# A change to a kernel

A Trainium2 kernel in Tile. Each change is traced through the code before it is run; then its result is given, and at the end why.

## The inputs

From the reference program:

~~~python
kernel_name = 'mk_conv_preact_d2_conv_nchw64_e1c7c7'
def setup_inputs(seed: int = 0):
    np.random.seed(seed)
    _w = jnp.asarray
    def _rec_inputs():
        import jax
        import jax.numpy as jnp
        _gk = jax.random.key(seed)
        x = -0.0006537 + 1.001 * jax.random.normal(jax.random.fold_in(_gk, 1), (4, 64, 96, 96), jnp.float32)
        return x
    x = _rec_inputs()
    def _L0_conv_setup():
        import jax, jax.numpy as jnp
        import numpy as np
        key = jax.random.key(seed)
        ks = jax.random.split(key, 10)
        B, C, H, W = (4, 64, 96, 96)
        C8 = C // 8
        R = C // 16
        s = 0.05
        return {'x': jax.random.normal(ks[0], (B, C, H, W), dtype=jnp.float32), 'wq': jax.random.normal(ks[1], (C8, C), dtype=jnp.float32) * s, 'bq': jnp.zeros((C8,), dtype=jnp.float32), 'wk': jax.random.normal(ks[2], (C8, C), dtype=jnp.float32) * s, 'bk': jnp.zeros((C8,), dtype=jnp.float32), 'wv': jax.random.normal(ks[3], (C, C), dtype=jnp.float32) * s, 'bv': jnp.zeros((C,), dtype=jnp.float32), 'ca_w1': jax.random.normal(ks[4], (R, C), dtype=jnp.float32) * s, 'ca_w2': jax.random.normal(ks[5], (C, R), dtype=jnp.float32) * s}
    _L0_conv_all = _L0_conv_setup()
    _L0_conv_in = {k: v for k, v in _L0_conv_all.items() if k in ('wq', 'bq', 'wk', 'bk', 'wv', 'bv', 'ca_w1', 'ca_w2', )}
    del _L0_conv_all
    def _L1_conv_setup():
        import jax, jax.numpy as jnp
        import numpy as np
        key = jax.random.key(seed)
        ks = jax.random.split(key, 5)
        B, C_in, C_out, H, W, k = (16, 64, 64, 256, 256, 16)
        scale = 1.0 / (C_in * C_out)
        return {'u': jax.random.normal(ks[0], (B, C_in, H, W), dtype=jnp.float32), 'W_pos_re': scale * jax.random.normal(ks[1], (C_in, C_out, k, k), dtype=jnp.float32), 'W_pos_im': scale * jax.random.normal(ks[2], (C_in, C_out, k, k), dtype=jnp.float32), 'W_neg_re': scale * jax.random.normal(ks[3], (C_in, C_out, k, k), dtype=jnp.float32), 'W_neg_im': scale * jax.random.normal(ks[4], (C_in, C_out, k, k), dtype=jnp.float32)}
    _L1_conv_all = _L1_conv_setup()
    _L1_conv_in = {k: v for k, v in _L1_conv_all.items() if k in ('W_pos_re', 'W_pos_im', 'W_neg_re', 'W_neg_im', )}
    del _L1_conv_all
    return {
        "x": x,
        "L0_conv_wq": _L0_conv_in["wq"],
        "L0_conv_bq": _L0_conv_in["bq"],
        "L0_conv_wk": _L0_conv_in["wk"],
        "L0_conv_bk": _L0_conv_in["bk"],
        "L0_conv_wv": _L0_conv_in["wv"],
        "L0_conv_bv": _L0_conv_in["bv"],
        "L0_conv_ca_w1": _L0_conv_in["ca_w1"],
        "L0_conv_ca_w2": _L0_conv_in["ca_w2"],
        "L1_conv_W_pos_re": _L1_conv_in["W_pos_re"],
        "L1_conv_W_pos_im": _L1_conv_in["W_pos_im"],
        "L1_conv_W_neg_re": _L1_conv_in["W_neg_re"],
        "L1_conv_W_neg_im": _L1_conv_in["W_neg_im"],
    }
~~~

## The kernel

This version passes the check below. Parts that the changes do not touch are left out, as marked.

~~~python
from contextlib import ExitStack
import concourse.bass as bass
import concourse.tile as tile
from concourse import mybir
from concourse._compat import with_exitstack
F32 = mybir.dt.float32
F32R = mybir.dt.float32r
AF = mybir.ActivationFunctionType
ALU = mybir.AluOpType
AX = mybir.AxisListType
PSUM = bass.MemoryType.PSUM
P = 128
B, C, H, W = 4, 64, 96, 96
N = H * W
NPAIR = B // 2
C8 = C // 8
R = C // 16
KW = 16
KH = 32
NB = 512
NBLK = N // NB
NCH = N // P
TILES = 2 * NCH
SIZE, HEAD = 7, 3
DIRECT = 7
AHEAD = 6 * SIZE
ALL = NPAIR * NBLK * TILES
ENGINES = {mybir.EngineType.PE, mybir.EngineType.Activation, mybir.EngineType.DVE}
LAG = 8
SIDE = 4
U = KH * KW * 4
UPAD = 4 * SIDE
STRIP = 8 * W
SQ = 32
NSQ = H // SQ
NSTRIP = N // STRIP
ADDED = (6, 8, 10)
GN_EPS = 1e-5
QK = 4 * C8
FIRST = {"wq": P, "wk": P, "wv": P + QK, "pav": P, "bq": 1, "bk": 1, "low": 2, "nhalf": 1,
         "bv": P, "bqk": QK}
SECOND = {"w1": 2 * R, "w2": P, "ident": P, "fw": 2 * KW, "fh": 4 * KH, "gh": 2 * H, "gw": 4 * W}
PLACE, _at = {}, 0
for _name, _n in {**FIRST, **SECOND}.items():
    PLACE[_name] = slice(_at, _at + _n)
    _at += _n
NCONST = _at
NFIRST = sum(FIRST.values())
NSLOT = 6
NLATE = 3 * NSQ * P
@with_exitstack
def tile_kernel(ctx: ExitStack, tc: tile.TileContext, x, cst, late, spec, out):
# ... lines 53 to 55 left out
    const = ctx.enter_context(tc.tile_pool(name="const", bufs=1))
    xpool = ctx.enter_context(tc.tile_pool(name="xpool", bufs=1))
    small = ctx.enter_context(tc.tile_pool(name="small", bufs=2))
    dram = ctx.enter_context(tc.tile_pool(name="dram", bufs=1, space=bass.MemoryType.DRAM))
    cs = const.tile([P, NCONST], F32, tag="cs", name="cs")
    xs = []
    for p in range(NPAIR):
        xt = xpool.tile([P, N], F32, tag=f"x{p}", name=f"x{p}")
        for s in range(9):
            cols = bass.ts(s, N // 9)
            queue = nc.scalar if p == 0 and s % 2 else nc.sync
            queue.dma_start(xt[:, cols], xf[bass.ts(p, P), cols])
        if p == 0:
# ... lines 69 to 71 left out
    vT = xpool.tile([P, NCH, P], F32, tag="vT", name="vT")
    def named(name, rows=P):
        return cs[:rows, PLACE[name]]
    pav, nhalf, low_sb, ident = named("pav"), named("nhalf"), named("low"), named("ident")
    turn = [0]
    def evacuate(dst, src):
        turn[0] ^= 1
        if turn[0]:
            nc.vector.tensor_copy(dst, src)
        else:
            nc.scalar.copy(dst, src)
    def group_stats(stats, bank, name):
        mv = small.tile([P, 2], F32, tag=f"mv_{name}", name=f"mv_{name}", bufs=1)
        mr = small.tile([P, 2], F32, tag=f"mr_{name}", name=f"mr_{name}")
        t = small.tile([P, 1], F32, tag="t", name=f"t_{name}")
        def first():
            nc.vector.bn_aggr(mv, stats.rearrange("p s k -> p (s k)"))
        def second():
            pm = bank(f"pm_{name}")
            nc.tensor.matmul(pm[:, 0:1], pav, mv[:, 0:1], start=True, stop=True)
            nc.vector.tensor_copy(mr[:, 0:1], pm[:, 0:1])
            d = small.tile([P, 1], F32, tag="d", name=f"d_{name}")
            nc.vector.tensor_tensor(d, mv[:, 0:1], mr[:, 0:1], ALU.subtract)
            nc.vector.scalar_tensor_tensor(t, d, d, mv[:, 1:2], ALU.mult, ALU.add)
        def third():
            pv = bank(f"pv_{name}")
            last = nc.tensor.matmul(pv[:, 0:1], pav, t, start=True, stop=True)
            ve = small.tile([P, 1], F32, tag="ve", name=f"ve_{name}")
            nc.vector.tensor_scalar(ve, pv[:, 0:1], GN_EPS, None, ALU.add)
            nc.gpsimd.tensor_tensor(mr[:, 1:2], ve, nhalf, ALU.pow)
            return last
        return mr, [first, second, third], mv
    def normalize(dst, src, mr):
        nc.vector.tensor_scalar(dst, src, mr[:, 0:1], mr[:, 1:2], ALU.subtract, ALU.mult)
    class Layer1:
        def __init__(self, p, gate, bank, move, queues):
            self.p, self.gate, self.bank, self.move, self.queues = p, gate, bank, move, queues
            self.vd = dram.tile([KH, 32, KW * C], F32, tag=f"vd{p}", name=f"vd_{p}")
            self.vt = None
        def combine(self, s, old):
            cols = bass.ts(s, STRIP)
            nc.vector.scalar_tensor_tensor(xs[self.p][:, cols], xs[self.p][:, cols], self.gate,
                                           old, ALU.mult, ALU.add)
        def spread(self, mr):
            p = self.p
            self.rs = small.tile([P, 3, 2], F32, tag="rs", name=f"rs_{p}")
# ... lines 118 to 124 left out
            m = small.tile([P, 2], F32, tag="m", name=f"m_{p}")
# ... lines 126 to 129 left out
        def constant_mode(self):
            for part in range(2):
                rows = bass.ts(part, C)
                at = self.ut[rows, 2 * part:2 * part + 2]
                nc.vector.tensor_tensor(at, at, self.rs[rows, 2, :], ALU.add)
# ... lines 135 to 176 left out
    class Hidden(Layer1):
        def __init__(self, p, gate, bank, move, work):
            super().__init__(p, gate, bank, move, (nc.sync,) * 3)
            self.work = work
            self.stats = small.tile([P, 2 * NSTRIP, 6], F32, tag="stats1", name=f"stats1_{p}")
            self.olds, self.xts, self.ah = {}, {}, None
            self.xd = dram.tile([NSTRIP, P, STRIP], F32, tag=f"xd{p}", name=f"xd_{p}")
            self.ad = dram.tile([H, 2 * KW, P], F32, tag=f"ad{p}", name=f"ad_{p}")
            self.zd = dram.tile([H, 2 * KW, 2, C], F32, tag=f"zd{p}", name=f"zd_{p}")
        def more_room(self):
            room = self.work.tile([P, 2 * KW * P], F32, tag="ah", name=f"room_{self.p}")
            rooms = [room[:, bass.ts(i, KW * C)] for i in range(4)]
            self.wts = (self.wts + rooms[:3]) * (KH // 8)
            self.place_of_vt = lambda: rooms[3]
        def fetch(self, s):
            p = self.p
            self.olds[s] = self.work.tile([P, STRIP], F32, tag="old", bufs=2, name=f"old_{p}_{s}")
            nc.sync.dma_start(self.olds[s], xf[bass.ts(p, P), bass.ts(s, STRIP)])
        def result(self, s, x1d):
            cols, old = bass.ts(s, STRIP), self.olds[s]
            if s + 1 < NSTRIP:
                self.fetch(s + 1)
            self.combine(s, old)
            nc.sync.dma_start(x1d[:, cols], xs[self.p][:, cols])
            nc.vector.transpose(old, xs[self.p][:, cols])
            nc.sync.dma_start(self.xd[s], old)
            for i in (2 * s, 2 * s + 1):
                nc.vector.bn_stats(self.stats[:, i, :], xs[self.p][:, bass.ts(i, STRIP // 2)])
        def turned(self, s):
            self.xts[s] = self.work.tile([W, STRIP // W * P], F32, tag="xT", bufs=2,
                                         name=f"xT_{self.p}_{s}")
            for n in range(NSQ):
                nc.sync.dma_start(
                    self.xts[s][bass.ts(n, SQ), :].rearrange("w (h k c) -> w h k c", k=4, c=SQ),
                    self.xd[s].rearrange("(k w) (h n c) -> n w h k c", k=4, n=NSQ, c=SQ)[n])
        def stats_steps(self):
            mr, steps, _ = group_stats(self.stats, self.bank, f"l1_{self.p}")
            return steps + [lambda: self.spread(mr)]
        def along_w(self, m):
# ... lines 216 to 220 left out
            ae = self.work.tile([P, NB], F32, tag="ae", bufs=2, name=f"ae_{self.p}_{m}")
            self.move(ae, pa)
            if self.ah is None:
                self.ah = self.work.tile([P, 2 * KW * P], F32, tag="ah", name=f"ah_{self.p}")
# ... lines 225 to 231 left out
        def along_h(self, b):
# ... lines 233 to 245 left out
            t = self.work.tile([P, NB], F32, tag="ae", bufs=2, name=f"t_{self.p}_{b}")
# ... lines 247 to 254 left out
        def weights(self, rows):
            for h in rows:
                nc.sync.dma_start(self.wts[h], spec[h])
        def back_h(self, e, half, b):
            first = e * KW + half * (KW // 2)
            ks, rows = slice(first, first + KW // 2), bass.ts(b, 2 * KH)
            pz = self.bank(f"pz_{self.p}_{b}_{e}_{half}")
            nc.tensor.matmul(pz[:H, :], named("gh")[rows, bass.ts(e, H)],
                             self.vt[rows, bass.ts(half, KW // 2 * C)], start=True, stop=True)
            zt = self.work.tile([P, NB], F32, tag="ae", bufs=2, name=f"zt_{self.p}_{b}_{first}")
            self.move(zt[:H, :], pz[:H, :])
            nc.sync.dma_start(self.zd[:, ks, b, :],
                                     zt[:H, :].rearrange("h (k o) -> h k o", o=C))
            if b == 1:
                for j in range(4):
                    nc.sync.dma_start(
                        self.z[32 * j + first:32 * j + first + KW // 2, :, :],
                        self.zd[j::4, ks, :, :].rearrange("h k b o -> k h (b o)"))
        def back_w(self, i, x1d):
            s = i // 2
            cols = bass.ts(s, STRIP)
            if i % 2 == 0:
                self.old = self.work.tile([P, STRIP], F32, tag="old", bufs=2,
                                          name=f"x1_{self.p}_{s}")
                nc.sync.dma_start(self.old, x1d[:, cols])
            py = self.bank(f"py_{self.p}_{i}")
            for b in range(2):
                nc.tensor.matmul(py[bass.ts(b, C), :4 * W], self.z[:, i, bass.ts(b, C)],
                                 named("gw"), start=True, stop=True)
            o = self.old[:, bass.ts(i % 2, 4 * W)]
            nc.vector.tensor_tensor(o, py[:, :4 * W], o, ALU.add)
            if i % 2:
                nc.sync.dma_start(outf[bass.ts(self.p, P), cols], self.old)
    with tc.tile_pool(name="work", bufs=1) as work, \
            tc.tile_pool(name="kv", bufs=1) as kvp, \
            tc.tile_pool(name="q", bufs=2) as qp, \
            tc.tile_pool(name="att", bufs=1) as attp, \
            tc.tile_pool(name="ps_s", bufs=1, space=PSUM) as ps_s:
        banks = ps_s.tile([P, 8, NB], F32, tag="banks", name="banks")
        spare = [0]
        at = attp.tile([P, 14, NB], F32, tag="at", name="at")
        kT = kvp.tile([P, NBLK, NB // 2], F32R, tag="kT", name="kT")
        split = [dram.tile([NBLK, QK, 3, NB], F32, tag=f"qk{p}", name=f"qk_{p}") for p in range(NPAIR)]
        def bank_a(name):
            return banks[:, spare[0], :]
        def halves(src, bias, name):
            shape = [P, src.shape[-1]]
            u = qp.tile(shape, F32, tag="turned", name=f"full_{name}")
            h = qp.tile(shape, F32R, tag="t", name=f"high_{name}", bufs=1)
            nc.vector.tensor_scalar(u, src, bias, None, ALU.add)
            nc.vector.tensor_copy(h, u)
            return u, h
        projected = [None]
        attended = [None]
        mark = [None]
        def low_or_high(dst, u, h, is_low):
            mark[0] = nc.vector.scalar_tensor_tensor(dst, h.bitcast(F32), is_low, u,
                                                     ALU.mult, ALU.add)
        def later(step):
            with tc.issue_after(mark[0].ins):
                step()
        def keys(p, s):
            pp = bank_a(f"pk_{p}_{s}")
            for e in range(2):
                cols = bass.ts(e, P // 2)
                projected[0] = nc.tensor.matmul(
                    pp[cols, :NB // 2], named("wk")[:, cols],
                    xs[p][:, bass.ts(2 * s + e, NB // 2)], start=True, stop=True)
            ku, kh = halves(pp[:, :NB // 2], named("bk"), f"k_{p}_{s}")
            low_or_high(kT[:, s, :], ku, kh, low_sb[:, 1:2])
        def values_of(p, s, width=P + QK):
            pp = banks[:, spare[0]:spare[0] + 2, :2 * width].rearrange(
                "p h (a m) -> p h a m", a=2)
            src = xs[p][:, bass.ts(s, NB)].rearrange("p (a m h) -> p a h m", a=2, h=2)
            for h in range(2):
                for a in range(2):
                    for e in range(2):
                        projected[0] = nc.tensor.matmul(
                            pp[bass.ts(e, P // 2), h, a, :], src[:, a, h, bass.ts(e, P // 2)],
                            named("wv")[:, :width], start=True, stop=True)
            def values():
                nc.vector.tensor_tensor(
                    vT[:, 4 * s:4 * s + 4, :].rearrange("p (h a) m -> p h a m", h=2),
                    pp[:, :, :, :P],
                    named("bv").unsqueeze(1).unsqueeze(1).to_broadcast([P, 2, 2, P]), ALU.add)
            if width == P:
                return values()
            u = qp.tile([P, 2, 2, QK], F32, tag="u", name=f"u_{p}_{s}", bufs=1)
            t = qp.tile([P, 3, 2, 2, QK], F32R, tag="t", name=f"t_{p}_{s}", bufs=1)
            nc.vector.tensor_tensor(
                u, pp[:, :, :, P:].rearrange("p h a m -> p a h m"),
                named("bqk").unsqueeze(1).unsqueeze(1).to_broadcast([P, 2, 2, QK]), ALU.add)
            values()
            of = u.rearrange("p a h (b t o) -> p t b (a h) o", b=2, t=2)
            pieces = [(of[:, 1, b].unsqueeze(3).to_broadcast([P, 4, C8, 2]),
                       t[:, b].rearrange("p a h (l o y) -> p l (a h) o y", l=2, y=2))
                      for b in range(2)]
            pieces += [(of[:, 0].rearrange("p b k o -> p k b o"),
                        t[:, 2].rearrange("p a h (b o l) -> p l (a h) b o", b=2, l=2))]
            for whole, to in pieces:
                nc.vector.tensor_copy(to[:, 0], whole)
                nc.vector.tensor_tensor(to[:, 1], whole, to[:, 0].bitcast(F32), ALU.subtract)
            turned = qp.tile([P, 3, 2, NB // 8], F32, tag="turned", name=f"turned_{p}_{s}")
            nc.vector.transpose(turned.rearrange("p k a (m h) -> p (k a) h m", h=2),
                                t.rearrange("p k a h m -> p (k a) h m").bitcast(F32))
            for g in range(4):
                nc.sync.dma_start(
                    split[p][s].rearrange("r k (a g m) -> g r (k a) m", a=2, g=4)[g],
                    turned[bass.ts(g, QK)].rearrange("r k a m -> r (k a) m"))
        def known_keys(p, s):
            for r in range(4):
                nc.gpsimd.dma_start(
                    kT[bass.ts(r, QK), s, :].bitcast(F32),
                    split[p][s][:, r % 2, bass.ts(r // 2, NB // 2)])
        def queries(p, n):
            q = qp.tile([P, NB], F32R, tag="q", name=f"q_{p}_{n}")
            for i in range(8):
                nc.sync.dma_start(
                    q[bass.ts(i, QK // 2), :].bitcast(F32),
                    split[p][n][bass.ts(i // 2 % 2, QK // 2), 2, :])
            return q
        def first_queries():
            pq = bank_a("pq_first")
            projected[0] = nc.tensor.matmul(pq, named("wq"), xs[0][:, :NB], start=True, stop=True)
            qu, qh = at[:, 12, :], at[:, 13, :].bitcast(F32R)
            nc.vector.tensor_scalar(qu, pq, named("bq"), None, ALU.add)
            nc.vector.tensor_copy(qh, qu)
            q = qp.tile([P, NB], F32R, tag="q", name="q_first")
            low_or_high(q, qu, qh, low_sb[:, 0:1])
            return q
        def energies(t):
            for i in range(total[t] - sizes[t], total[t]):
                r = 32 * (i % 4)
                nc.tensor.matmul(banks[:, bank_of(i), :],
                                 kT[r:r + 32, i % TILES // 8, :].rearrange(
                                     "r (m h) -> r h m", h=2)[:, i // 4 % 2],
                                 ask[i // TILES][r:r + 32, :], start=True, stop=True)
        def bank_of(i):
            return order[burst[i]][i - total[burst[i]] + sizes[burst[i]]]
        def parts(t):
            head = heads[t]
            for lo, part in ((0, order[t][:head]), (head, order[t][head:])):
                if part:
                    yield 7 * (t % 2) + lo, min(part), len(part)
        def place(i):
            of, bank, _ = next(p for p in parts(burst[i]) if p[1] <= bank_of(i) < p[1] + p[2])
            return of + bank_of(i) - bank
        def sigmoids(t):
            for of, bank, n in parts(t):
                nc.scalar.activation(at[:, of:of + n, :], banks[:, bank:bank + n, :], AF.Sigmoid)
        def values_times(t):
            h = done[t - 1] if t else 0
            while h < done[t]:
                n = 1 if h % 2 or h + 1 == done[t] else 2
                yield h // 2, slice(h % 2 * NB // 2, (h % 2 + n) * NB // 2)
                h += n
        def attend(items):
            for pair, cols in items:
                n, j = divmod(pair, NCH)
                acc = banks[:, 7 - n % 2 * 7, :]
                for b in range(2):
                    half = slice(b * C, (b + 1) * C)
                    attended[0] = nc.tensor.matmul(
                        acc[half, cols], vT[:, j, half], at[:, place(2 * pair + b), cols],
                        start=(j == 0), stop=(j == NCH - 1 and cols.stop == NB))
                if j == NCH - 1 and cols.stop == NB:
                    p, m = divmod(n, NBLK)
                    blk = xs[p][:, bass.ts(m, NB)]
                    nc.vector.scalar_tensor_tensor(blk, acc, 1.0, blk, ALU.mult, ALU.add,
                                                   accum_out=sums[p][:, m:m + 1])
                    mark[0] = nc.vector.tensor_reduce(maxs[p][:, m:m + 1], blk, AX.X, ALU.max)
        def stats_of(p):
            stats = small.tile([P, NBLK, 6], F32, tag="stats", name=f"stats0_{p}")
            mr, steps, mv = group_stats(stats, bank_a, f"l0_{p}")
            each = [lambda s=s: nc.vector.bn_stats(stats[:, s, :], xs[p][:, bass.ts(s, NB)])
                    for s in range(NBLK)]
            norm = [lambda s=s: normalize(xs[p][:, bass.ts(s, NB)], xs[p][:, bass.ts(s, NB)], mr)
                    for s in range(NBLK)]
            return each + steps, norm, mv
        sums = [small.tile([P, NBLK], F32, tag=f"sums{p}", name=f"sums_{p}") for p in range(2)]
        maxs = [small.tile([P, NBLK], F32, tag=f"maxs{p}", name=f"maxs_{p}") for p in range(2)]
        def after(p):
            f = small.tile([P, 2], F32, tag="f", name=f"f_{p}")
            hid = small.tile([2 * R, 2], F32, tag="hid", name=f"hid_{p}")
            gate = small.tile([P, 1], F32, tag="gate", name=f"gate_{p}")
            def means():
                tot = small.tile([P, 1], F32, tag="tot", name=f"tot_{p}")
                nc.vector.tensor_reduce(tot, sums[p], AX.X, ALU.add)
                nc.vector.tensor_scalar(f[:, 0:1], tot, 1.0 / N, None, ALU.mult)
                nc.vector.tensor_reduce(f[:, 1:2], maxs[p], AX.X, ALU.max)
            def hidden():
                ph = bank_a(f"ph_{p}")
                nc.tensor.matmul(ph[:2 * R, 0:2], named("w1"), f, start=True, stop=True)
                nc.vector.tensor_scalar(hid, ph[:2 * R, 0:2], 0.0, None, ALU.max)
            def gates():
                pg = bank_a(f"pg_{p}")
                projected[0] = nc.tensor.matmul(pg[:, 0:2], named("w2", 2 * R), hid,
                                                start=True, stop=True)
                gsum = small.tile([P, 1], F32, tag="gsum", name=f"gsum_{p}")
                nc.vector.tensor_reduce(gsum, pg[:, 0:2], AX.X, ALU.add)
                nc.scalar.activation(gate, gsum, AF.Sigmoid)
            return gate, [means, hidden, gates], f
        def warm(s, n=NB):
            return nc.tensor.matmul(banks[:, 7, :n], xs[0][:, s * NB:s * NB + P], xs[0][:, s * NB:s * NB + n],
                                    start=True, stop=True)
        each, norm0, _ = stats_of(0)
        for s, step in enumerate(each):
            last = step()
            if s < NBLK:
                warm(s, NB // 2)
        with tc.issue_after(last.ins):
            warm(NBLK - 3)
        def warm_behind():
            with tc.issue_after(projected[0].ins):
                warm(NBLK - 1, NB // 2)
        norm0[0]()
        norm0[1]()
        spare[0] = 2
        keys(0, 0)
        warm_behind()
        spare[0] = 3
        q = first_queries()
        warm_behind()
        spare[0] = 0
        values_of(0, 0, P)
        warm_behind()
        together, alone, ends = {}, {}, {}
        def end(t, step):
            ends.setdefault(t, []).append(step)
        chain, ready, started = [], [0], [0]
        def follow(own, step, wait=1, since=0):
            chain.append((own, step, wait, since))
        early = []
        def fetch():
            held = xpool.tile([P, N], F32, tag="x0", name="w_early")
            early.extend(held[:, bass.ts(i, KW * C)] for i in range(9))
            for i, w in enumerate(early):
                nc.gpsimd.dma_start(w, spec[NSLOT + i])
        def second_layer(first):
            gate, steps, _ = after(0)
            end(first + 1, steps[0])
            for step in steps[1:]:
                follow(True, step, 2)
            l1 = Hidden(0, gate, bank_a, lambda dst, src: nc.vector.tensor_copy(dst, src), work)
            x1d = dram.tile([P, N], F32, tag="x1", name="x1d")
            end(first + 3, lambda: l1.fetch(0))
            for s in range(NSTRIP):
                end(first + 7 + 6 * s, lambda s=s: l1.result(s, x1d))
                end(first + 9 + 6 * s, lambda s=s: l1.turned(s))
            for m in range(H // 16):
                follow(True, lambda m=m: l1.along_w(m), 1, 22 + 12 * m)
            stats = l1.stats_steps()
            follow(None, stats[0])
            for step in stats[1:]:
                follow(True, step, 2)
            def workspace():
                ws = xpool.tile([P, N], F32, tag="x0", name="ws")
                l1.ut = ws[:, :U + UPAD]
                rows = [ws[:, U + UPAD + KW * C * i:U + UPAD + KW * C * (i + 1)]
                        for i in range(6)]
                l1.wts = rows[:5]
                l1.vms = [rows[5]] * (KH // 4)
                l1.z = ws[:, U + UPAD:U + UPAD + 3072].rearrange("q (h m) -> q h m", m=P)
                l1.weights(range(5))
            def more_room():
                l1.more_room()
                l1.weights(range(5, 8))
                l1.constant_mode()
            def mixing(q, half):
                l1.mix(q, half)
                if half and q + 2 < KH // 4:
                    l1.weights(range(4 * q + 8, 4 * q + 12))
            follow(None, workspace)
            for b in range(2):
                follow(True, lambda b=b: l1.along_h(b), 2)
            follow(None, more_room)
            for q in range(KH // 4):
                for half in range(2):
                    follow(True, lambda q=q, half=half: mixing(q, half), 2)
            for i in range(8):
                follow(True, lambda i=i: l1.back_h(i // 4, i // 2 % 2, i % 2), 2 if i else 7)
            for i in range(H // 4):
                follow(False, lambda i=i: l1.back_w(i, x1d), 2 if i else 9)
            follow(None, fetch, 30)
        each, norm1, mv1 = stats_of(1)
        again = vT.rearrange("p j m -> p (j m)")
        kept = [TILES * (NPAIR * NBLK - 1) + 2 * (STRIP // P) * (s + 1) for s in range(NSTRIP)]
        ask, asked, known, valued, normal, renewed, again_at = {0: q}, 1, 2, 2, 3, 0, 0
        heads = [HEAD]
        sizes, total, order, done, block, edges = [5], [5], [list(range(2, 7))], [], [], set()
        way = 1
        together[-1] = [None]
        while len(done) < len(sizes):
            t, was = len(done), done[-1] if done else 0
            n = max(1, -(-was // TILES))
            edge = TILES * n
            crossing = edge < min(ALL, total[t] - 1)
            block.append(n if crossing else n - 1)
            if crossing:
                edges.add(t)
                for i in range(4):
                    if n >= 10 and 4 * (n - 10) + i < NBLK:
                        end(t + 2 + i, norm1[4 * (n - 10) + i])
                    if 4 * (n - 1) + i <= NBLK:
                        end(t + 2 + i, each[4 * (n - 1) + i])
                if n in (6, 7):
                    alone[t + 3] = each[NBLK + n - 5]
                if n == NBLK:
                    second_layer(t)
                    ready[0] = started[0] = t
            elif total[t] < ALL:
                steps = together.setdefault(t, [])
                if known < DIRECT and known <= (total[t] + 2 * SIZE - 1) // 8:
                    steps.append((1, lambda s=known: keys(0, s)))
                    known += 1
                while (valued < min(NBLK, (total[t] + 4 * SIZE - 1) // 8 + 1)
                       and sum(n for n, _ in steps) <= 2):
                    steps.append((2, lambda s=valued: values_of(0, s)))
                    if valued >= DIRECT:
                        end(t, lambda s=valued: known_keys(0, s))
                    valued += 1
                while normal < min(NBLK, valued + 2):
                    end(t, norm0[normal])
                    normal += 1
                if renewed < NBLK and was >= TILES * (NBLK - 1) + 8 * (renewed + 1):
                    steps.append((2, lambda s=renewed: values_of(1, s)))
                    end(t, lambda s=renewed: known_keys(1, s))
                    renewed += 1
                if asked < NPAIR * NBLK and total[t] + AHEAD >= TILES * asked:
                    end(t, lambda n=asked: ask.update({n: queries(n // NBLK, n % NBLK)}))
                    asked += 1
                while chain and not steps and t not in alone:
                    own, step, wait, since = chain[0]
                    if t < max(ready[0] + wait, started[0] + since):
                        break
                    if own:
                        alone[t] = step
                    elif own is None:
                        end(t, step)
                    else:
                        steps.append((1, step))
                    ready[0] = t
                    chain.pop(0)
            if total[t] == ALL:
                done.append(ALL)
                break
            few = crossing or t in alone
            free = range(1, 7) if few else range(7) if block[t] % 2 == 0 else range(1, 8)
            if crossing:
                way = 1 if n % 2 else -1
            elif together.get(t - 1):
                way = -way
            heads.append(max(HEAD, sum(size for size, _ in together.get(t, ()))))
            order.append(list(free)[::way][:ALL - total[t]])
            sizes.append(len(order[-1]))
            total.append(total[t] + sizes[-1])
            to = was + sizes[-1]
            if to > total[t] - to % 2:
                to = max(total[-1] - LAG, min(to, total[t] - total[t] % 2))
            done.append(max(edge + 2, to) if crossing else min(edge, to))
            while again_at < NSTRIP and done[t] >= kept[again_at]:
                end(t, lambda s=again_at: nc.sync.dma_start(
                    again[:, bass.ts(s, STRIP)], xf[bass.ts(1, P), bass.ts(s, STRIP)]))
                again_at += 1
        T = len(sizes)
        for s in range(again_at, NSTRIP):
            end(T - 1, lambda s=s: nc.sync.dma_start(
                again[:, bass.ts(s, STRIP)], xf[bass.ts(1, P), bass.ts(s, STRIP)]))
        burst = [t for t, size in enumerate(sizes) for _ in range(size)]
        assert not chain and renewed == NBLK and asked == NPAIR * NBLK
        energies(0)
        sigmoids(0)
        later(norm0[2])
        spare[0] = 7
        keys(0, 1)
        spare[0] = 0
        values_of(0, 1)
        with tc.manual_schedule(engines=ENGINES):
            put_off = []
            for t in range(T):
                if t + 1 < T:
                    energies(t + 1)
                if t in alone:
                    spare[0] = block[t] % 2 * 7
                    alone[t]()
                items = list(values_times(t))
                old = sum(1 for pair, _ in items if t and 2 * pair < total[t - 1])
                attend(items[:old])
                if t + 1 < T:
                    sigmoids(t + 1)
                at_work = next((i for i in range(old, len(items)) if sum(
                    c.stop - c.start for _, c in items[:i]) >= (heads[min(t + 1, T - 1)] + 1) * NB // 2), len(items))
                attend(items[old:at_work])
                i = 0
                for size, step in together.get(t, ()):
                    spare[0] = min(order[t + 1][i:i + size])
                    i += size
                    step()
                attend(items[at_work:])
                put_off += ends.get(t, [])
                if t + 1 not in edges:
                    for step in put_off:
                        step()
                    put_off = []
        spare[0] = 7
        gate, steps, f = after(1)
        with tc.issue_after(attended[0].ins):
            for n in (NB, NB // 2):
                nc.tensor.matmul(banks[:, 3, :n], cs[:, :P], cs[:, :n], start=True, stop=True)
        for step in steps:
            step()
    with tc.tile_pool(name="tail", bufs=1, reuse_waits="tile") as tail, \
            ExitStack() as banks:
        def psum(name, bufs=1):
            return banks.enter_context(
                tc.tile_pool(name=name, bufs=bufs, space=PSUM, reuse_waits="tile"))
        def place_of(tag, name):
            return tail.tile([P, KW * C], F32, tag=tag, name=name)
        def weight(tag, h):
            wts[h] = place_of(tag, f"w_{h}")
            nc.gpsimd.dma_start(wts[h], spec[h])
        wts = {NSLOT + i: w for i, w in enumerate(early)}
        for h in range(NSLOT - 4):
            weight(f"w{h}", h)
        lc = tail.tile([P, NLATE], F32, tag="late", name="lc")
        nc.gpsimd.dma_start(lc, late)
        fw = lc[:, :NSQ * P]
        fh = lc[:, NSQ * P:3 * NSQ * P].rearrange("q (s m) -> q s m", s=2)
        w_mid = tail.tile([P, 4 * KW * C], F32, tag="z", name="w_mid")
        for i in range(4):
            wts[NSLOT - 4 + i] = w_mid[:, bass.ts(i, KW * C)]
            nc.gpsimd.dma_start(wts[NSLOT - 4 + i], spec[NSLOT - 4 + i])
        def occupy(n, behind, pool):
            pd = pool.tile([P, NB], F32, tag="idle", name=f"idle_{behind.ins.name}")
            with tc.issue_after(behind.ins):
                for _ in range(n):
                    nc.tensor.matmul(pd, cs[:, :P], cs[:, :NB], start=True, stop=True)
        small_bank = psum("ps_m")
        l1 = Layer1(1, gate, lambda name: small_bank.tile([P, NB], F32, tag="m", name=name),
                    evacuate, (nc.sync, nc.gpsimd, nc.scalar))
        l1.wts = wts
        occupy(4, projected[0], small_bank)
# ... lines 697 to 699 left out
        less = small.tile([P, 1], F32, tag="less", name="less")
        nc.vector.tensor_scalar(less, mv[:, 0:1], -1.0, None, ALU.mult)
        squares = small.tile([P, NSTRIP], F32, tag="squares", name="squares")
        pa_bank, pu_bank = psum("ps_w"), psum("ps_u")
        pu = [pu_bank.tile([P, NB], F32, tag=f"u{b}", name=f"pu_{b}") for b in range(2)]
# ... lines 705 to 709 left out
        for s in range(NSTRIP):
# ... lines 711 to 718 left out
            if i == 0:
                pa = pa_bank.tile([P, 2 * NB], F32, tag="a", name=f"pa_{n}", bufs=2)
# ... lines 721 to 740 left out
        var = small.tile([P, 1], F32, tag="var", name="var")
# ... lines 742 to 756 left out
        l1.ut = tail.tile([P, U + UPAD], F32, tag="u", name="u_1")
# ... lines 758 to 773 left out
        l1.vms = [tail.tile([P, KW * C], F32, tag="vm", bufs=4, name=f"vm_{q}")
# ... lines 775 to 777 left out
        l1.bank = lambda name: mix_bank.tile([P, NB], F32, tag="v", name=name, bufs=7)
# ... lines 779 to 785 left out
        pz = [[pz_bank.tile([P, NB], F32, tag=f"z{b}{i}", name=f"pz_{b}_{i}") for i in range(4)]
# ... lines 787 to 795 left out
        z = tail.tile([P, P, SQ], F32, tag="z", name="z_1")
# ... lines 797 to 803 left out
        HG = 4
        rows_of = x1.rearrange("q (j g m) -> q g j m", j=NSQ, m=HG * W)
        for g in range(SQ // HG):
            py = py_bank.tile([P, NSQ, NB], F32, tag="y", name=f"py_{g}")
# ... lines 808 to 817 left out
def _constants(l0):
    import numpy as np
    kh = np.r_[0:KH // 2, H - KH // 2:H]
# ... lines 821 to 828 left out
    def put(name, what, rows=slice(0, P)):
        a[rows, PLACE[name]] = what
    for name, w, bias in (("wq", "wq", "bq"), ("wk", "wk", "bk")):
# ... lines 832 to 846 left out
    put("bv", np.tile(l0["bv"], 2)[None, :])
# ... lines 848 to 854 left out
    put("gh", np.tile(np.concatenate(gh, 1), (2, 1)))
# ... lines 856 to 858 left out
    for c, s in ((ch, sh), (sh, -ch)):
        for n in range(NSQ):
            rows = slice(n * SQ, (n + 1) * SQ)
            m = np.concatenate([np.kron(np.eye(2), c[rows]), np.kron(np.eye(2), s[rows])], 1)
            b.append(np.tile(m, (2, 1)))
    return a, np.concatenate(b, 1).astype(np.float32)
def kernel(**inputs):
# ... lines 866 to 881 left out
    for name, a in sent.items():
        arrays[f"in_{name}_dram"] = np.ascontiguousarray(a)
        args.append(nc.dram_tensor(f"in_{name}_dram", a.shape, mybir.dt.from_np(a.dtype),
                                   kind="ExternalInput").ap())
    args.append(nc.dram_tensor("out_0_dram", (B, C, H, W), F32, kind="ExternalOutput").ap())
# ... lines 887 to 891 left out
~~~

## The check

Each version is built for the chip and then run in the instruction-level simulator with its race detector on. The run must end, and the outputs must be finite and agree with the reference within bounds. A version can fail by a data race, a semaphore race, a deadlock, NaN or inf, wrong values, a read of memory that it has not written, or a refusal by the build. The simulator fills memory that was never written with NaN and refuses most reads of bytes that still belong to an earlier tile. Tile gives a tile its slot at its first write; tiles of one tag take their slots in the order in which the code first writes them, while other ready work may be reordered; a deadlock over slots is found when the kernel is built.

## Change 1, to the kernel above

~~~diff
--- before.py
+++ after.py
@@ -21,7 +21,7 @@
 NBLK = N // NB
 NCH = N // P
 TILES = 2 * NCH
-SIZE, HEAD = 7, 3
+SIZE, HEAD = 7, 4
 DIRECT = 7
 AHEAD = 6 * SIZE
 ALL = NPAIR * NBLK * TILES
@@ -293,17 +293,10 @@
         banks = ps_s.tile([P, 8, NB], F32, tag="banks", name="banks")
         spare = [0]
         at = attp.tile([P, 14, NB], F32, tag="at", name="at")
-        kT = kvp.tile([P, NBLK, NB // 2], F32R, tag="kT", name="kT")
+        kT = kvp.tile([P, NBLK, 2, P], F32R, tag="kT", name="kT")
         split = [dram.tile([NBLK, QK, 3, NB], F32, tag=f"qk{p}", name=f"qk_{p}") for p in range(NPAIR)]
         def bank_a(name):
             return banks[:, spare[0], :]
-        def halves(src, bias, name):
-            shape = [P, src.shape[-1]]
-            u = qp.tile(shape, F32, tag="turned", name=f"full_{name}")
-            h = qp.tile(shape, F32R, tag="t", name=f"high_{name}", bufs=1)
-            nc.vector.tensor_scalar(u, src, bias, None, ALU.add)
-            nc.vector.tensor_copy(h, u)
-            return u, h
         projected = [None]
         attended = [None]
         mark = [None]
@@ -320,8 +313,16 @@
                 projected[0] = nc.tensor.matmul(
                     pp[cols, :NB // 2], named("wk")[:, cols],
                     xs[p][:, bass.ts(2 * s + e, NB // 2)], start=True, stop=True)
-            ku, kh = halves(pp[:, :NB // 2], named("bk"), f"k_{p}_{s}")
-            low_or_high(kT[:, s, :], ku, kh, low_sb[:, 1:2])
+            shape = [P, NB // 2]
+            u = qp.tile(shape, F32, tag="turned", name=f"full_k_{p}_{s}")
+            h = qp.tile(shape, F32R, tag="t", name=f"high_k_{p}_{s}", bufs=1)
+            nc.vector.tensor_scalar(u.rearrange("p (h m) -> p m h", h=2),
+                                    pp[:, :NB // 2].rearrange("p (m h) -> p m h", h=2),
+                                    named("bk"), None, ALU.add)
+            def rest():
+                nc.vector.tensor_copy(h, u)
+                low_or_high(kT[:, s, :, :].rearrange("p h m -> p (h m)"), u, h, low_sb[:, 1:2])
+            return rest
         def values_of(p, s, width=P + QK):
             pp = banks[:, spare[0]:spare[0] + 2, :2 * width].rearrange(
                 "p h (a m) -> p h a m", a=2)
@@ -338,34 +339,39 @@
                     pp[:, :, :, :P],
                     named("bv").unsqueeze(1).unsqueeze(1).to_broadcast([P, 2, 2, P]), ALU.add)
             if width == P:
-                return values()
+                values()
+                return None
             u = qp.tile([P, 2, 2, QK], F32, tag="u", name=f"u_{p}_{s}", bufs=1)
             t = qp.tile([P, 3, 2, 2, QK], F32R, tag="t", name=f"t_{p}_{s}", bufs=1)
             nc.vector.tensor_tensor(
                 u, pp[:, :, :, P:].rearrange("p h a m -> p a h m"),
                 named("bqk").unsqueeze(1).unsqueeze(1).to_broadcast([P, 2, 2, QK]), ALU.add)
             values()
-            of = u.rearrange("p a h (b t o) -> p t b (a h) o", b=2, t=2)
-            pieces = [(of[:, 1, b].unsqueeze(3).to_broadcast([P, 4, C8, 2]),
-                       t[:, b].rearrange("p a h (l o y) -> p l (a h) o y", l=2, y=2))
-                      for b in range(2)]
-            pieces += [(of[:, 0].rearrange("p b k o -> p k b o"),
-                        t[:, 2].rearrange("p a h (b o l) -> p l (a h) b o", b=2, l=2))]
-            for whole, to in pieces:
-                nc.vector.tensor_copy(to[:, 0], whole)
-                nc.vector.tensor_tensor(to[:, 1], whole, to[:, 0].bitcast(F32), ALU.subtract)
-            turned = qp.tile([P, 3, 2, NB // 8], F32, tag="turned", name=f"turned_{p}_{s}")
-            nc.vector.transpose(turned.rearrange("p k a (m h) -> p (k a) h m", h=2),
-                                t.rearrange("p k a h m -> p (k a) h m").bitcast(F32))
-            for g in range(4):
-                nc.sync.dma_start(
-                    split[p][s].rearrange("r k (a g m) -> g r (k a) m", a=2, g=4)[g],
-                    turned[bass.ts(g, QK)].rearrange("r k a m -> r (k a) m"))
+            def rest():
+                of = u.rearrange("p a h (b t o) -> p t b (a h) o", b=2, t=2)
+                pieces = [(of[:, 1, b].unsqueeze(3).to_broadcast([P, 4, C8, 2]),
+                           t[:, b].rearrange("p a h (l o y) -> p l (a h) o y", l=2, y=2))
+                          for b in range(2)]
+                pieces += [(of[:, 0].rearrange("p b k o -> p k b o"),
+                            t[:, 2].rearrange("p a h (b o l) -> p l (a h) b o", b=2, l=2))]
+                for whole, to in pieces:
+                    nc.vector.tensor_copy(to[:, 0], whole)
+                    nc.vector.tensor_tensor(to[:, 1], whole, to[:, 0].bitcast(F32), ALU.subtract)
+                turned = qp.tile([P, 3, 2, NB // 8], F32, tag="turned", name=f"turned_{p}_{s}")
+                nc.vector.transpose(turned.rearrange("p k a (m h) -> p (k a) h m", h=2),
+                                    t.rearrange("p k a h m -> p (k a) h m").bitcast(F32))
+                for g in range(4):
+                    nc.sync.dma_start(
+                        split[p][s].rearrange("r k (a g m) -> g r (k a) m", a=2, g=4)[g],
+                        turned[bass.ts(g, QK)].rearrange("r k a m -> r (k a) m"))
+            return rest
         def known_keys(p, s):
+            come = work.tile([P, STRIP], F32, tag="old", bufs=2, name=f"come_{p}_{s}")[:, :NB // 2]
             for r in range(4):
-                nc.gpsimd.dma_start(
-                    kT[bass.ts(r, QK), s, :].bitcast(F32),
-                    split[p][s][:, r % 2, bass.ts(r // 2, NB // 2)])
+                nc.gpsimd.dma_start(come[bass.ts(r, QK), :],
+                                    split[p][s][:, r % 2, bass.ts(r // 2, NB // 2)])
+            return lambda: nc.vector.tensor_copy(
+                kT[:, s, :, :], come.rearrange("p (m h) -> p h m", h=2))
         def queries(p, n):
             q = qp.tile([P, NB], F32R, tag="q", name=f"q_{p}_{n}")
             for i in range(8):
@@ -386,8 +392,7 @@
             for i in range(total[t] - sizes[t], total[t]):
                 r = 32 * (i % 4)
                 nc.tensor.matmul(banks[:, bank_of(i), :],
-                                 kT[r:r + 32, i % TILES // 8, :].rearrange(
-                                     "r (m h) -> r h m", h=2)[:, i // 4 % 2],
+                                 kT[r:r + 32, i % TILES // 8, i // 4 % 2, :],
                                  ask[i // TILES][r:r + 32, :], start=True, stop=True)
         def bank_of(i):
             return order[burst[i]][i - total[burst[i]] + sizes[burst[i]]]
@@ -470,7 +475,7 @@
         norm0[0]()
         norm0[1]()
         spare[0] = 2
-        keys(0, 0)
+        keys(0, 0)()
         warm_behind()
         spare[0] = 3
         q = first_queries()
@@ -481,6 +486,10 @@
         together, alone, ends = {}, {}, {}
         def end(t, step):
             ends.setdefault(t, []).append(step)
+        def arrive(t, p, s):
+            come = []
+            end(t, lambda: come.append(known_keys(p, s)))
+            end(t + 3, lambda: come[0]())
         chain, ready, started = [], [0], [0]
         def follow(own, step, wait=1, since=0):
             chain.append((own, step, wait, since))
@@ -541,9 +550,20 @@
         kept = [TILES * (NPAIR * NBLK - 1) + 2 * (STRIP // P) * (s + 1) for s in range(NSTRIP)]
         ask, asked, known, valued, normal, renewed, again_at = {0: q}, 1, 2, 2, 3, 0, 0
         heads = [HEAD]
-        sizes, total, order, done, block, edges = [5], [5], [list(range(2, 7))], [], [], set()
+        sizes, total, order, done, block, edges = [5], [5], [[4, 5, 6, 3, 2]], [], [], set()
         way = 1
-        together[-1] = [None]
+        def bank_order(few, odd, n):
+            if way < 0:
+                odd = not odd
+            if few:
+                a = [4, 5, 6, 3, 2, 1]
+            elif not odd:
+                a = [4, 5, 6, 3, 2, 1, 0]
+            elif 0 < n < HEAD:
+                a = [5, 6, 7, 4, 3, 2, 1]
+            else:
+                a = [4, 5, 6, 7, 3, 2, 1]
+            return a if way > 0 else [7 - bank for bank in a]
         while len(done) < len(sizes):
             t, was = len(done), done[-1] if done else 0
             n = max(1, -(-was // TILES))
@@ -571,14 +591,14 @@
                        and sum(n for n, _ in steps) <= 2):
                     steps.append((2, lambda s=valued: values_of(0, s)))
                     if valued >= DIRECT:
-                        end(t, lambda s=valued: known_keys(0, s))
+                        arrive(t, 0, valued)
                     valued += 1
                 while normal < min(NBLK, valued + 2):
                     end(t, norm0[normal])
                     normal += 1
                 if renewed < NBLK and was >= TILES * (NBLK - 1) + 8 * (renewed + 1):
                     steps.append((2, lambda s=renewed: values_of(1, s)))
-                    end(t, lambda s=renewed: known_keys(1, s))
+                    arrive(t, 1, renewed)
                     renewed += 1
                 if asked < NPAIR * NBLK and total[t] + AHEAD >= TILES * asked:
                     end(t, lambda n=asked: ask.update({n: queries(n // NBLK, n % NBLK)}))
@@ -599,13 +619,11 @@
                 done.append(ALL)
                 break
             few = crossing or t in alone
-            free = range(1, 7) if few else range(7) if block[t] % 2 == 0 else range(1, 8)
-            if crossing:
-                way = 1 if n % 2 else -1
-            elif together.get(t - 1):
+            if together.get(t - 1):
                 way = -way
-            heads.append(max(HEAD, sum(size for size, _ in together.get(t, ()))))
-            order.append(list(free)[::way][:ALL - total[t]])
+            beside = sum(size for size, _ in together.get(t, ()))
+            heads.append(HEAD - 1 if 0 < beside < HEAD else HEAD)
+            order.append(bank_order(few, block[t] % 2, beside)[:ALL - total[t]])
             sizes.append(len(order[-1]))
             total.append(total[t] + sizes[-1])
             to = was + sizes[-1]
@@ -626,9 +644,9 @@
         sigmoids(0)
         later(norm0[2])
         spare[0] = 7
-        keys(0, 1)
+        keys(0, 1)()
         spare[0] = 0
-        values_of(0, 1)
+        values_of(0, 1)()
         with tc.manual_schedule(engines=ENGINES):
             put_off = []
             for t in range(T):
@@ -645,12 +663,15 @@
                 at_work = next((i for i in range(old, len(items)) if sum(
                     c.stop - c.start for _, c in items[:i]) >= (heads[min(t + 1, T - 1)] + 1) * NB // 2), len(items))
                 attend(items[old:at_work])
-                i = 0
+                i, put_by = 0, []
                 for size, step in together.get(t, ()):
                     spare[0] = min(order[t + 1][i:i + size])
                     i += size
-                    step()
+                    put_by.append(step())
                 attend(items[at_work:])
+                for step in put_by:
+                    if step:
+                        step()
                 put_off += ends.get(t, [])
                 if t + 1 not in edges:
                     for step in put_off:
~~~

### Trace

1. The diff, hunk by hunk.
 - `HEAD` goes from 3 to 4.
 - `kT` becomes `[P, NBLK, 2, P]`, with the same bytes per partition. `halves` is removed and written out inside `keys`.
 - `keys` writes `u` (tag "turned") at once. `rest` writes `h` (tag "t") and `kT`.
 - `values_of` writes `u` (tag "u", bufs=1) at once. `rest` reads it into `t` (tag "t", bufs=1), then "turned" and DRAM `split`.
 - `known_keys` loads by DMA into a tile of tag "old" (bufs=2) and returns a DVE copy into `kT`.
 - `energies` reads `kT[r:r + 32, s, i // 4 % 2, :]`.
 - The prologue calls `keys(...)()` and `values_of(0, 1)()`.
 - `arrive` puts the DMA at `end(t)` and the copy at `end(t + 3)`.
 - `bank_order` replaces the `free`/`way` lists, and `heads` follows.
 - The burst loop gathers each `step()` result in `put_by` and runs them after `attend(items[at_work:])`.

2. Layout of `kT`. `keys` writes `u` through `"p (h m) -> p m h"` from a source viewed as `"p (m h) -> p m h"`, so column 2m+h lands at h*128+m. The old read took `"r (m h) -> r h m"` at index h, which is the same 128 columns. The `known_keys` copy uses `"p (m h) -> p h m"` into `[P, 2, P]`, which matches. The layout question closes on those views. The PSUM-source and SBUF-source DVE operands here start at partition 0.

3. The schedule by hand. `sizes[0]` is 5. No early burst is crossing, since `edge` is 144, so each later order has 7 banks and `total` runs 5, 12, 19, 26, 33, 40, 47, 54, 61. Start with known=2, valued=2.
 - t=0: 2 <= 18//8 gives keys 2. Valued 2 < 32//8+1=5 gives values 2, sum 3, stop.
 - t=1: 3 <= 25//8 gives keys 3, then values 3.
 - t=2: 4 <= 32//8 gives keys 4, then values 4.
 - t=3: 5 <= 39//8=4 is false, so no keys. Valued 5 < 53//8+1=7 gives values 5, sum 2. The test `<= 2` still holds and 6 < 7, so values 6 follows, sum 4.
 - t=4: 5 <= 46//8 gives keys 5. 7 < 60//8+1=8 gives values 7 and `arrive(4, 0, 7)`.

4. Banks beside the steps. With `beside` 3 and `way` positive, the head is 3. Keys take bank 4 and values take `[5, 6]`; mirrored, these are 3 and `[2, 1]`. Each pair is adjacent and lies within the head. `parts` then sees 4..6 and 0..3, contiguous. With `beside` 4 the head is 4; an order `[4, 5, 6, 3, ...]` would give the second step min 3, so banks 3 and 4, and bank 4 was also used by the first step. Does that overwrite live data? The first step's PSUM reads, the add into `u` and `values()`, are written before the second step's matmuls, and both are accesses of the one `banks` tile. The dependency tracking orders them, so the overlap costs time only.

5. A burst with one keys and one values step, t=0. The keys step writes `u` in "turned". The values step writes `u_0_2` in tag "u". `put_by` then runs the keys rest (`h` in "t", read into `kT`) and the values rest (`t` in "t"). First writes into "t" come keys before values, and the keys readers stand before the values writer. Can the single "t" slot cycle here? No: in DVE order the release precedes the next write.

6. The burst with two values steps, t=3, in issue order on DVE:
 - `values_of(0, 5)`: `nc.vector.tensor_tensor(u, ...)` fills `u_0_5`; `values()`; `rest` is returned, not run.
 - `values_of(0, 6)`: `nc.vector.tensor_tensor(u, ...)` first writes `u_0_6`, same tag "u", `bufs=1`.
 - After `attend(items[at_work:])`: rest of 5, whose `nc.vector.tensor_copy(to[:, 0], whole)` and subtracts read `u_0_5`.
 
 Does `u_0_6` have a slot when its write comes up? The only "u" slot still belongs to `u_0_5`, released after its last accessor, a DVE instruction in the rest of 5. That rest stands later in the DVE order. Before the change the pieces ran inside `values_of`, so `u_0_5` was finished before `u_0_6`.

7. Could DVE run the rest of 5 ahead of the `u_0_6` write? The loop is inside `tc.manual_schedule(engines=ENGINES)` and `ENGINES` holds `mybir.EngineType.DVE`, so its order is the written one; the VectorE queue is strict FIFO, as the Trainium skill's TensorE page states. The write of `u_0_6` waits for a release that needs a later DVE instruction. That is a cycle over slots, found at build.

8. The remaining place, `arrive`. For s=7 the copy into `kT[:, 7]` runs at the end of iteration 7. Tile 56 (8*7) lies in burst 8, tiles 54..60, and `energies(8)` is called at the top of iteration 7. So the matmul reads `kT[:, 7]` before anyone has written it: `keys` covers only s < `DIRECT`. This second fault would show as a never-written read, but only in a run that the build has let through.

9. The "old" slots for pair 1. Blocks arrive about one a burst and live three bursts with two slots. Does this stall for ever? The waiting writer is a gpsimd DMA, and the freeing copy at t+3 on DVE does not wait for it, so the stall ends by itself in the early arrivals. Later copies were not followed further.

10. Weighing. Forecast: the slot cycle at t=3 is met when the kernel is built, on the fixed DVE order, and comes before anything is simulated. The early read of `kT[:, 7]` is certain by program order too, but is met only if the build were to move the DVE work. A pass would need both to be closed by some line, and none is printed. A deadlock is expected.

Verdict before the run: it deadlocks (chance of passing: 3 in 100).

### Result

The version deadlocked.

~~~text
DeadlockException: Deadlock detected!
Tile ws_9626 (needed by I-9627, InstDMACopy from kernel.py::257) is waiting for a slot of tag 'x0' of pool 'xpool' (bufs=1); all of that tag's slots are held by x0_67.
Tile u_0_6_427 (needed by I-429, InstTensorTensor from kernel.py::346) is waiting for a slot of tag 'u' of pool 'q' (bufs=1); all of that tag's slots are held by u_0_5_415.
Tile q_0_2_1368 (needed by I-1369, InstDMACopy from kernel.py::378) is waiting for a slot of tag 'q' of pool 'q' (bufs=2); all of that tag's slots are held by q_0_1_966, q_first_178.
If the tiles on a line above must be live at the same time, raise bufs= for their tag or give some of them another tag.
  line 908, in kernel: with tile.TileContext(nc) as tc:
~~~

## Trying a fix

Steps 6 and 7 found this: the message's `u_0_6_427` waits for `u_0_5_415`, whose rest stands later on DVE. The first rest must run before a second values step. Step 8's late copy of `kT[:, 7]` is mended too, by placing it at `t + 2`.

~~~diff
--- before.py
+++ after.py
@@ -490,5 +490,5 @@
             come = []
             end(t, lambda: come.append(known_keys(p, s)))
-            end(t + 3, lambda: come[0]())
+            end(t + 2, lambda: come[0]())
         chain, ready, started = [], [0], [0]
         def follow(own, step, wait=1, since=0):
@@ -666,4 +666,6 @@
                 i, put_by = 0, []
                 for size, step in together.get(t, ()):
+                    if i == 2:
+                        put_by.pop()()
                     spare[0] = min(order[t + 1][i:i + size])
                     i += size
~~~

Only a values step first in its burst leaves `i` at 2, so `u_0_5` is released before `u_0_6` is written, without more SBUF. For blocks 7 to 17 of pair 0, the copy at `t + 2` ends just before the burst that reads it. The `ends` list then holds that copy before the next "old" load, so two slots suffice. A fault in the new bank orders that the deadlock hid is the remaining risk; the orders recounted look sound. Chance of passing: 85 in 100.

The patched version passed the check.

The pass confirms the two edits together; neither was run alone, nor on a chip. The message also lists waits for tags "x0" and "q"; the patch changes neither tag, and the build went through. The patch cures the fault: block 5's rest reads `u_0_5` before block 6 writes `u_0_6`. It gives up the deferral for the first of two values steps, which is met at t=3 alone. `bufs=2` for tag "u", not run, would break this cycle too, but its 512 more bytes a partition do not fit: the SBUF pools open together here already take 212,672 bytes of about 208 KiB.

## Why change 1 failed

The deciding rule is the check's: a tile takes its slot at its first write, and tiles of one tag do so in the code's order. When the release that a write waits for stands after that write in the same fixed engine order, the slot can never come free. Before the change the same two steps met at t=3, but `values_of` read all of `u` before it returned.

On a chip. The build stops while the instructions are being ordered, so no program exists and nothing reaches a chip.

The trace in hindsight. The forecast was right, by the real cause, which steps 3, 6 and 7 reach.

Step 4 is false in one place and supposes a wrong order in another. "mirrored, these are 3 and `[2, 1]`": at t=1 `block` is 0 and `way` is -1, so the order starts `[2, 1, 0, ...]`, with keys in 2 and values in 0 and 1. "bank 4 was also used by the first step" supposes an order that the burst with two values steps does not have: at t=3 the order starts `[3, 2, 1, 0, ...]`, so the pairs are 2, 3 and 0, 1, disjoint.

Step 7's reading of `manual_schedule` is supported by the message. Step 8's early read of `kT[:, 7]` recounts correctly but was not run; in the patched version that copy stands at the end of iteration 6, before `energies(8)`. Step 9 stopped short. With the copy at `t + 2`, each "old" slot of pair 0 is freed before the second load after it, which is what the try counted. It does not hold for block 16 of pair 1: blocks 16 and 17 arrive one and two bursts after the crossing at which `second_layer` is called, and `l1.fetch(0)` stands before the copy of block 16 in the same `ends` list. That load is issued from SP, which is not in `ENGINES`, and the copy does not wait for it, so it waits for the slot without a cycle.

To carry over. When a function's second half is deferred to a later point of a fixed engine order, list every tile it still reads or writes and check that no instruction placed before that point in the same order is the first write of a tile of the same tag beyond its `bufs`. A writer outside that order only waits, unless the deferred work depends in turn on it or on work held up behind it.
